# A change to a kernel

A Trainium2 kernel in raw Bass. Each change is traced through the code before it is run; then its result is given, and at the end why.

## The inputs

From the reference program:

~~~python
kernel_name = 'mk_seq_postln_d2_jaxref_r8_8f329f'
~~~

The reference program's inputs, by name, type and shape:

~~~text
L0_attn_x: float32 [2, 1024, 256]
L0_attn_w_qkv: float32 [256, 768]
L0_attn_w_out: float32 [256, 256]
L0_attn_ln_scale: float32 [16]
L0_attn_ln_bias: float32 [16]
L0_ffn_gate_w: float32 [2, 256]
L0_ffn_w_gate: float32 [2, 1024, 256]
L0_ffn_w_up: float32 [2, 1024, 256]
L0_ffn_w_down: float32 [2, 256, 1024]
L1_attn_Wq: float32 [256, 256]
L1_attn_bq: float32 [256]
L1_attn_Wk: float32 [256, 256]
L1_attn_bk: float32 [256]
L1_attn_Wv: float32 [256, 256]
L1_attn_bv: float32 [256]
L1_attn_Wo: float32 [256, 256]
L1_attn_bo: float32 [256]
L1_ffn_gate_w: float32 [256, 32]
L1_ffn_wg: float32 [32, 256, 96]
L1_ffn_wu: float32 [32, 256, 96]
L1_ffn_wd: float32 [32, 96, 256]
L1_ffn_sg: float32 [256, 192]
L1_ffn_su: float32 [256, 192]
L1_ffn_sd: float32 [192, 256]
~~~

## The kernel

This version passes the check below. Parts that the changes do not touch are left out, as marked.

~~~python
from contextlib import ExitStack
import numpy as np
import concourse.bass as bass
from concourse import mybir
F32 = mybir.dt.float32
F32R = mybir.dt.float32r
BF16 = mybir.dt.bfloat16
ALU = mybir.AluOpType
ACT = mybir.ActivationFunctionType
X_AXIS = mybir.AxisListType.X
XY_AXES = mybir.AxisListType.XY
P = 128
BATCH, SEQ, CH = 2, 1024, 256
TILES = SEQ // P
ALL_TILES = BATCH * TILES
KB = CH // P
BANK = 512
QCH = 512
EPS = 1e-5
WEIGHTS_AHEAD = 2
MASKED = -1e30
class Engine:
    def __init__(self, sem, one_by_one=False):
        self.sem, self.count, self.queue = sem, 0, []
        self.one_by_one = one_by_one
    def __call__(self, issue, *waits):
        if self.one_by_one and self.count:
            waits += ((self.sem, self.count),)
        self.count += 1
        self.queue.append((issue, tuple(flat(waits)), True))
        return (self.sem, self.count)
    def quiet(self, issue, *waits):
        self.queue.append((issue, tuple(flat(waits)), False))
    def play(self, eng):
        reached = {}
        for issue, waits, signals in self.queue:
            for sem, value in waits:
                if reached.get(sem, 0) < value:
                    eng.wait_ge(sem, value)
                    reached[sem] = value
            inst = issue(eng)
            if signals:
                inst.then_inc(self.sem, 1)
def flat(waits):
    for w in waits:
        if w is None:
            continue
        if isinstance(w, list):
            yield from flat(w)
        else:
            yield w
class Ring:
    def __init__(self, n):
        self.readers, self.at = [None] * n, 0
    def take(self):
        slot = self.at
        self.at = (self.at + 1) % len(self.readers)
        return slot, self.readers[slot]
    def give(self, slot, *tokens):
        self.readers[slot] = list(tokens)
def copy_on_pool(eng, out, in_):
    return eng.tensor_scalar(out, in_, 1.0, 0.0, ALU.mult, ALU.add)
class AttentionShape:
    def __init__(self, heads, softmax):
        self.heads, self.softmax = heads, softmax
        self.d = CH // heads
        self.rows = 32 if softmax else 64
        self.heads_per_group = P // self.rows
        self.groups = heads // self.heads_per_group
        self.quads = heads // 4
        self.groups_per_quad = 4 // self.heads_per_group
        self.v_row = heads * (self.d + 1) + 32
def build_program(nc, ins, out):
    ctx = ExitStack()
    with ctx:
        def sb(name, shape, dt=F32, stack=ctx):
            return stack.enter_context(nc.sbuf_tensor(name, shape, dt))
        def sem(name):
            return ctx.enter_context(nc.semaphore(name))
        pe, act, dve = (Engine(sem(f"{n}_done")) for n in ("pe", "act", "dve"))
        pool = Engine(sem("pool_done"), one_by_one=True)
        sync = Engine(None)
        def load(name, dst, src, *waits):
            s = sem(f"loaded_{name}")
            sync.quiet(lambda e: e.dma_start(dst, src).then_inc(s, 16), *waits)
            return (s, 16)
        def fence():
            return [(e.sem, e.count) for e in (pe, act, dve, pool)]
        psum = ctx.enter_context(nc.psum_tensor("psum", [P, 8 * BANK], F32))
        pairs = Ring(3)
        o_read = [None, None]
        x = sb("x", [P, ALL_TILES, CH])
        stage = sb("stage", [P, 3072])
        ident = sb("ident", [P, P])
        ident_bf = sb("ident_bf", [P, P], BF16)
        later = sb("later", [P, 2, P])
        later_bf = sb("later_bf", [P, 2, P], BF16)
        ln_stats = sb("ln_stats", [P, ALL_TILES, 6])
        ln_mean_var = sb("ln_mean_var", [P, ALL_TILES, 2])
        ln_sd = sb("ln_sd", [P, ALL_TILES])
        ln_rstd = sb("ln_rstd", [P, ALL_TILES])
        x_dram = ins["x"].rearrange("b (t p) c -> p (b t) c", p=P)
        out_dram = out.rearrange("b (t p) c -> p (b t) c", p=P)
        ident_in = load("ident", ident[:], ins["ident"])
        x_ready = [None] * (ALL_TILES // 4)
        for c in range(ALL_TILES // 4):
            x_ready[c] = load(f"x{c}", x[:, 4 * c:4 * c + 4, :], x_dram[:, 4 * c:4 * c + 4, :])
        later_in = load("later", later[:], ins["later"])
        mask_ready = [dve(lambda e: e.tensor_copy(ident_bf[:], ident[:]), ident_in),
                      dve(lambda e: e.tensor_copy(later_bf[:], later[:]), later_in)]
        def split(src, hi, lo, src_ready, free=None):
            t = pool(lambda e: copy_on_pool(e, hi, src), src_ready, free)
            return pool(lambda e: e.tensor_tensor(lo, src, hi.bitcast(F32), ALU.subtract), t)
        def products(dst, lhs, rhs, last=True, first=True):
            terms = []
            for (lh, ll), (rh, rl) in zip(lhs, rhs):
                terms += [(lh, rh), (lh, rl), (ll, rh)]
            return [(lambda e, a=a, b=b, s=first and i == 0, z=last and i == len(terms) - 1:
                     e.matmul(dst, a, b, start=s, stop=z)) for i, (a, b) in enumerate(terms)]
        def to_channels(src, hi, lo, src_ready, free):
            slot, slot_free = pairs.take()
# ... lines 122 to 135 left out
        def layernorm(c, ready):
# ... lines 137 to 148 left out
            return done[-1]
        def zero(dst, *waits):
            rows, n = dst.shape
            return act(lambda e: e.activation(dst, ident[0:rows, 0:1].to_broadcast([rows, n]), ACT.Copy, scale=0.0),
                       ident_in, *waits)
        stage_free = [None]
        def attention(layer, shape, start):
            s = ExitStack()
            H, d, R = shape.heads, shape.d, shape.rows
            HG = shape.heads_per_group
            def buf(name, sh, dt=F32):
                return sb(f"{name}{layer}", sh, dt, s)
# ... lines 161 to 180 left out
            ROTATING = 6
            def rotated(u, which):
                return probs[:, u // 2, 2 * (u % 2) + which, :]
            def masked_k(slot):
                return km[:, slot] if slot < 2 else xt[:, :].rearrange("p (h n) -> p h n", h=4)
            def pieces(rows, slot):
                return rows[:, slot, :].rearrange("p (t h f) -> p t h f", t=TILES, h=HG)
# ... lines 188 to 196 left out
                             wo_lo[:, :, :].rearrange("p k n -> p (k n)"), wo_in, start)
            stage_free[0] = wo_ready
            v_ones = pool(lambda e: e.memset(v[:], 1.0), start)
            rows_clear = [dve(lambda e: e.memset(q_rows[:].bitcast(F32), 0.0), start),
                          dve(lambda e: e.memset(k_rows[:].bitcast(F32), 0.0), start),
                          [zero(km[:, i, h, :], start) for i in range(2) for h in range(4)]]
            if shape.softmax:
                rows_clear.append(dve(lambda e: e.memset(
                    pieces(k_rows, 0)[:, :, :, 3 * d:3 * d + 2].bitcast(F32), 1.0), rows_clear[1]))
                neg_max = buf("neg_max", [P, 2, TILES, 4])
                flat_ao = ao[0:2].rearrange("p t n -> p (t n)")
                bias, bias_low = flat_ao[:, 0:4 * CH], flat_ao[:, 4 * CH:8 * CH]
                bias_rows = buf("bias_rows", [2, 4 * CH], F32R)
                pick = buf("pick", [2, 2])
                ones_f = buf("ones_f", [2, P])
                ones = buf("ones", [2, P], F32R)
                b_in = [load(f"bias{r}", bias[r:r + 1, :], ins["bias"].rearrange("(a n) -> a n", a=1), start)
                        for r in range(2)]
                b_in.append(load("pick", pick[:], ins["pick"], start))
                b = dve(lambda e: e.tensor_copy(bias_rows[:], bias), b_in)
                b = dve(lambda e: e.tensor_tensor(bias_low, bias, bias_rows[:].bitcast(F32), ALU.subtract), b)
                b = dve(lambda e: e.tensor_scalar(bias_low, bias_low, pick[:, 1:2], None, ALU.mult), b)
                b = dve(lambda e: e.scalar_tensor_tensor(bias_rows[:], bias_rows[:].bitcast(F32), pick[:, 0:1],
                                                         bias_low, ALU.mult, ALU.add), b)
                o = dve(lambda e: e.memset(ones_f[:], 1.0), start)
                bias_ready = [b, dve(lambda e: e.tensor_copy(ones[:], ones_f[:]), o)]
# ... lines 223 to 235 left out
            def x_to_channels(b, c, free):
                cols = slice(c * 512, (c + 1) * 512)
                return to_channels(lambda i: x[:, b * TILES + 4 * c + i, :], xt_hi[:, :, cols], xt_lo[:, :, cols],
                                   x_ready[2 * b + c], free)
            norms_due = []
            for b in range(BATCH):
# ... lines 242 to 246 left out
                def project(t):
                    slot, slot_free = pairs.take()
                    base = slot * 1024
                    cols = slice(t * P, (t + 1) * P)
                    first = True
                    for k in range(KB):
                        for a, w in ((xt_hi, w_hi), (xt_hi, w_lo), (xt_lo, w_hi)):
                            end = k == KB - 1 and a is xt_lo and not shape.softmax
                            pe.quiet(lambda e, a=a, w=w, k=k, f=first, z=end: e.matmul(
                                psum[:, base:base + 512], a[:, k, cols], w[:, k, 0:512], start=f, stop=z),
                                xt_done[t // 4], slot_free, w_ready)
                            mm = (lambda e, a=a, w=w, k=k, f=first, z=end: e.matmul(
                                psum[:, base + 512:base + 768], a[:, k, cols], w[:, k, 512:768], start=f, stop=z))
                            first = False
                            if end:
                                projected = pe(mm)
                            else:
                                pe.quiet(mm)
                    if shape.softmax:
                        pe.quiet(lambda e: e.matmul(psum[:, base:base + 512], ones[:], bias_rows[:, 0:512],
                                                    start=False, stop=True), bias_ready)
                        projected = pe(lambda e: e.matmul(psum[:, base + 512:base + 768], ones[:],
                                                          bias_rows[:, 512:768], start=False, stop=True))
                    vv = v[:, t, 0:H * (d + 1)].rearrange("p (h e) -> p h e", h=H)[:, :, 0:d]
                    v_out = act(lambda e: e.activation(
                        vv, psum[:, base + 512:base + 768].rearrange("p (h e) -> p h e", h=H), ACT.Copy),
                        projected, v_ones, before)
                    v_done.append(v_out)
                    u = t % ROTATING
                    pq = psum[:, base:base + 512].rearrange("p (s h e) -> p s h e", s=2, h=H)
                    ra = rotated(u, 0).rearrange("p (s h e) -> p s h e", s=2, h=H)
                    rb = rotated(u, 1).rearrange("p (s h e) -> p s h e", s=2, h=H)
                    h2 = d // 2
                    def table(tb, lo, hi):
                        return tb[:, t, :, lo:hi].unsqueeze(2).to_broadcast([P, 2, H, hi - lo])
                    free = [before, chain.get(("free", u))]
                    a1 = dve(lambda e: e.tensor_tensor(ra, pq, table(cos, 0, d), ALU.mult),
                             projected, cos_in, free)
                    dve(lambda e: e.tensor_tensor(rb[:, :, :, 0:h2], pq[:, :, :, h2:d], table(sin, 0, h2),
                                                  ALU.mult), sin_in)
                    b2 = dve(lambda e: e.tensor_tensor(rb[:, :, :, h2:d], pq[:, :, :, 0:h2],
                                                       table(sin, h2, d), ALU.mult))
                    pairs.give(slot, v_out, b2)
                    if shape.softmax:
                        done = dve(lambda e: e.tensor_tensor(qk[:, t].rearrange("p s (h e) -> p s h e", h=H),
                                                             ra, rb, ALU.add), b2)
                        qk_done[t] = done
                        chain["free", u] = done
                        return
                    ra2 = rotated(u, 0).rearrange("p (g e) -> p g e", e=d)
                    rb2 = rotated(u, 1).rearrange("p (g e) -> p g e", e=d)
                    m = mom[:, u]
                    r = dve(lambda e: e.tensor_tensor(rotated(u, 0), rotated(u, 0), rotated(u, 1), ALU.add), b2)
                    r = dve(lambda e: e.tensor_reduce(m[:, 0], ra2, X_AXIS, ALU.add), r)
                    r = dve(lambda e: e.tensor_scalar(m[:, 0], m[:, 0], 1.0 / d, None, ALU.mult), r)
                    r = dve(lambda e: e.tensor_tensor(ra2, ra2, m[:, 0].unsqueeze(2).to_broadcast([P, 2 * H, d]),
                                                      ALU.subtract), r)
                    chain["sq", t] = act(lambda e: e.activation(rb2, ra2, ACT.Square), r)
                def spread(t):
                    u = t % ROTATING
                    m = mom[:, u]
                    rb2 = rotated(u, 1).rearrange("p (g e) -> p g e", e=d)
                    r = dve(lambda e: e.tensor_reduce(m[:, 1], rb2, X_AXIS, ALU.add), chain["sq", t])
                    r = dve(lambda e: e.tensor_scalar(m[:, 1], m[:, 1], 1.0 / d, EPS, ALU.mult, ALU.add), r)
                    chain["sd", t] = act(lambda e: e.activation(m[:, 2], m[:, 1], ACT.Sqrt), r)
# ... lines 312 to 326 left out
                group_ready, qt_ready, km_ready = {}, {}, {}
                def cut_pieces(g, t0=0, t1=TILES, hurry=False):
                    for _ in cutting(g, t0, t1, hurry):
                        pass
                def cutting(g, t0=0, t1=TILES, hurry=False):
                    if t0 == 0:
                        group_ready[g] = [*q_taken.take(), None]
                    slot, free = group_ready[g][0:2]
                    hd = slice(g * HG * d, (g + 1) * HG * d)
                    def src(which):
                        return qk[:, t0:t1, which, hd].rearrange("p t (h e) -> p t h e", h=HG)
                    def put(rows, at):
                        return pieces(rows, slot if rows is q_rows else 0)[:, t0:t1, :, at * d:(at + 1) * d]
                    def copy(dst, src, *waits):
                        if hurry:
                            return act(lambda e: e.activation(dst, src, ACT.Copy), *waits)
                        return pool(lambda e: copy_on_pool(e, dst, src), *waits)
                    hi_at = ((0, 1), (0, 2))
                    lo_at = ((2,), (1,)) if shape.softmax else ((2, 3), (1, 3))
                    waits = [qk_done[t0:t1], rows_clear, free, k_read[t0 // 4:t1 // 4]]
                    done = []
                    for which, rows in ((0, q_rows), (1, k_rows)):
                        hi = copy(put(rows, hi_at[which][0]), src(which), waits)
                        low = (dve if hurry else pool)(lambda e, w=which, r=rows: e.tensor_tensor(
                            put(r, lo_at[w][0]), src(w), put(r, hi_at[w][0]).bitcast(F32), ALU.subtract),
                            hi, waits)
                        yield
                        hi = copy(put(rows, hi_at[which][1]), src(which), waits)
                        last = [hi, low]
                        if not shape.softmax:
                            last.append(copy(put(rows, 3), put(rows, lo_at[which][0]).bitcast(F32), low))
                        elif which == 0:
                            last.append((dve if hurry else pool)(lambda e: e.memset(
                                pieces(q_rows, slot)[:, t0:t1, :, 3 * d:3 * d + 2].bitcast(F32), 0.0), waits))
                        done.append(last)
                        if which == 0:
                            yield
                    group_ready[g][2] = done
                def turn_pieces(g, t0=0, t1=TILES):
                    slot, _, done = group_ready[g]
                    cols = slice(t0 * P, t1 * P)
                    def turn(rows, at, ready):
                        pair, pair_free = pairs.take()
                        for t in range(t0, t1):
                            tr = (lambda e, t=t: e.transpose(
                                psum[:, pair * 1024 + (t - t0) * P:pair * 1024 + (t - t0 + 1) * P],
                                rows[:, at, t * P:(t + 1) * P].bitcast(F32), ident[:]))
                            if t == t1 - 1:
                                turned = pe(tr)
                            else:
                                pe.quiet(tr, ready, pair_free)
                        return pair, psum[:, pair * 1024:pair * 1024 + (t1 - t0) * P], turned
                    if t0 == 0:
                        q_slot, q_free = (qt_taken[0] if shape.softmax else qt_taken).take()
                        qt_ready[g] = (q_slot, [q_free])
                    q_slot, q_ready = qt_ready[g]
                    pair, at, turned = turn(q_rows, slot, done[0])
                    q_out = act(lambda e, at=at: e.activation(qt[:, q_slot, cols], at, ACT.Copy),
                                turned, q_ready[0], before)
                    pairs.give(pair, q_out)
                    q_ready.append(q_out)
                    pair, at, turned = turn(k_rows, 0, done[1])
                    for half in range(t0 // 4, t1 // 4):
                        k_read[half] = turned
                    if not shape.softmax and t1 == TILES:
                        q_taken.give(slot, turned)
                    k_out = act(lambda e, at=at: e.activation(kt[:, cols], at, ACT.Copy),
                                turned, kt_read[t0 // 4:t1 // 4], before)
                    pairs.give(pair, k_out)
                    quad, part = divmod(g, shape.groups_per_quad)
                    if part == 0 and t0 == 0:
                        m_slot, m_free = km_taken.take()
                        km_ready[quad] = [m_slot, m_free]
                    m_slot, m_free = km_ready[quad][0:2]
                    for h in range(HG):
                        r = slice(h * R, (h + 1) * R)
                        m_out = pool(lambda e, h=h, r=r: copy_on_pool(
                            e, masked_k(m_slot)[r, part * HG + h, cols], kt[r, cols]), k_out, m_free, rows_clear)
                    km_ready[quad].append(m_out)
                    for half in range(t0 // 4, t1 // 4):
                        kt_read[half] = m_out
                max_done = {}
                def max_units(g):
                    units = []
                    for i in range(TILES):
                        w = (i + 1) * P
                        per = 4 if w <= 256 else 2 if w <= 512 else 1
                        for h0 in range(0, 4, per):
                            units.append((i, w, h0, per))
                    return units
                def max_unit(g, unit):
                    i, w, h0, n = unit
                    slot, slot_free = pairs.take()
                    base = slot * 1024
                    q_slot, q_ready = qt_ready[g]
                    keys = masked_k(km_ready[g][0])
                    waits = [slot_free, q_ready, km_ready[g][2:], mask_ready]
                    q_cols = qt[:, q_slot, i * P:(i + 1) * P]
                    if w <= 256:
                        per, part, stride = 512 // w, w, w
                    elif w <= 512:
                        per, part, stride = 1, w, 512
                    else:
                        per, part, stride = 1, w // 2, 512
                    halves = w // part
                    for h in range(h0, h0 + n, per):
                        for c0 in range(0, w, part):
                            at = base + ((h - h0) * halves + c0 // part) * stride
                            last = c0 + part == w
                            pe.quiet(lambda e, h=h, at=at, c0=c0, z=not last: e.matmul(
                                psum[:, at:at + per * part].rearrange("p (h n) -> p h n", h=per), q_cols,
                                keys[:, h:h + per, c0:c0 + part], start=True, stop=z), waits)
                            if last:
                                dst = psum[:, at:at + per * part].rearrange(
                                    "p (h n) -> p h n", h=per)[:, :, part - P:part]
                                mm = (lambda e, dst=dst: e.matmul(
                                    dst, ident_bf[:], later_bf[:, 0, :].unsqueeze(1).to_broadcast([P, per, P]),
                                    start=False, stop=True))
                                if h == h0 + n - per:
                                    scored = pe(mm)
                                else:
                                    pe.quiet(mm)
                    view = psum[:, base:base + n * halves * stride].rearrange(
                        "p (h s n) -> p h s n", h=n, s=halves)[:, :, :, 0:part]
                    m = dve(lambda e: e.tensor_reduce(neg_max[:, g % 2, i, h0:h0 + n], view, XY_AXES, ALU.max,
                                                      negate=True), scored, max_done.get(("read", g - 2)), before)
                    pairs.give(slot, m)
                    max_done[g, i] = m
                    if i == TILES - 1 and h0 == 3:
                        qt_taken[0].give(q_slot, scored)
                def cut_max(g, half):
                    slot = group_ready[g][0]
                    t0, t1 = half * 4, half * 4 + 4
                    nm = neg_max[:, g % 2, t0:t1, :].unsqueeze(3)
                    at = pieces(q_rows, slot)[:, t0:t1, :, 3 * d:3 * d + 1]
                    at_lo = pieces(q_rows, slot)[:, t0:t1, :, 3 * d + 1:3 * d + 2]
                    m = pool(lambda e: copy_on_pool(e, at, nm), max_done[g, t1 - 1])
                    m = pool(lambda e: e.tensor_tensor(at_lo, nm, at.bitcast(F32), ALU.subtract), m)
                    if half:
                        max_done["read", g] = m
                    max_done["cut", g, half] = m
                def turn_max(g, half):
                    slot, m = group_ready[g][0], max_done["cut", g, half]
                    t0, t1 = half * 4, half * 4 + 4
                    pair, pair_free = pairs.take()
                    for t in range(t0, t1):
                        tr = (lambda e, t=t: e.transpose(
                            psum[:, pair * 1024 + (t - t0) * P:pair * 1024 + (t - t0 + 1) * P],
                            q_rows[:, slot, t * P:(t + 1) * P].bitcast(F32), ident[:]))
                        if t == t1 - 1:
                            turned = pe(tr)
                        else:
                            pe.quiet(tr, m, pair_free)
                    if half:
                        q_taken.give(slot, turned)
                    if half == 0:
                        q_slot, q_free = qt_taken[1].take()
                        qt_ready["max", g] = [q_slot, q_free]
                    q_slot, q_free = qt_ready["max", g][0:2]
                    q_out = act(lambda e: e.activation(qt[:, 2 + q_slot, half * 512:(half + 1) * 512],
                                                       psum[:, pair * 1024:pair * 1024 + 512], ACT.Copy),
                                turned, q_free, before)
                    pairs.give(pair, q_out)
                    qt_ready["max", g].append(q_out)
                weighed = []
                o_turn = {}
                def weigh(step):
                    quad, c, key, q0, w, slot, ready = step
                    bank = (6 + c) * BANK
                    bank_free = o_read[c] if key == 0 else None
                    for h in range(4):
                        at = (4 * quad + h) * (d + 1)
                        mm = (lambda e, h=h, at=at: e.matmul(
                            psum[32 * h:32 * h + 32, bank + q0:bank + QCH], v[:, key, at:at + 32],
                            probs[:, slot, h, 0:w], start=(key == 0), stop=(key == 4 * c + 3)))
                        if h == 3:
                            done = pe(mm)
                        else:
                            pe.quiet(mm, ready, bank_free, v_done)
                    p_taken.give(slot, done)
                    if key == 4 * c + 3:
                        if c == 0:
                            o_turn[quad] = list(oc_taken.take())
                        oc, oc_free = o_turn[quad][0:2]
                        o_out = act(lambda e: e.activation(o_cols[:, oc, c * QCH:(c + 1) * QCH],
                                                           psum[:, bank:bank + QCH], ACT.Copy), done, oc_free)
                        o_turn[quad].append(o_out)
                        o_read[c] = o_out
                def weights_step(quad, c, key):
                    j = key - 4 * c
                    q0 = max(j, 0) * P
                    w = QCH - q0
                    per = 2 if w > 256 else 4
                    keys = masked_k(km_ready[quad][0])
                    masks = j >= 0 and shape.softmax
                    p_slot, p_free = p_taken.take()
                    ready = []
                    for h0 in range(0, 4, per):
                        slot, slot_free = pairs.take()
                        base = slot * 1024
                        early = max(0, 256 - w)
                        stride = 512 if per == 2 else w + early
                        for h in range(h0, h0 + per):
                            if shape.softmax:
                                q_slot, q_ready = 2 + qt_ready["max", quad][0], qt_ready["max", quad][2 + c]
                            else:
                                q_slot, q_ready = qt_ready[2 * quad + h // 2]
                            at = base + (h - h0) * stride
                            mm = (lambda e, h=h, at=at, q_slot=q_slot: e.matmul(
                                psum[:, at:at + early + w], keys[:, h, key * P:(key + 1) * P],
                                qt[:, q_slot, c * QCH + q0 - early:(c + 1) * QCH], start=True, stop=not masks))
                            if masks:
                                pe.quiet(mm, slot_free, q_ready, km_ready[quad][2:])
                                mm = (lambda e, at=at: e.matmul(psum[:, at + early:at + early + P], ident_bf[:], later_bf[:, 1, :],
                                                                start=False, stop=True))
                            if h == h0 + per - 1:
                                scored = pe(mm, q_ready)
                            else:
                                pe.quiet(mm, slot_free, q_ready, km_ready[quad][2:])
                        view = psum[:, base:base + per * stride].rearrange("p (h n) -> p h n", h=per)[
                            :, :, early:early + w]
                        dst = probs[:, p_slot, h0:h0 + per, 0:w]
                        t = act(lambda e, view=view, dst=dst: e.activation(
                            dst, view, ACT.Exp if shape.softmax else ACT.Square), scored, p_free, qk_done)
                        pairs.give(slot, t)
                        if not shape.softmax:
                            where = pool if (key + h0 // 2) % 4 == 3 and j < 0 else dve
                            t = where(lambda e, dst=dst: e.tensor_tensor(dst, dst, dst, ALU.mult), t)
                        ready.append(t)
                    if j >= 0 and not shape.softmax:
                        dst = probs[:, p_slot, :, 0:P]
                        ready.append(pool(lambda e: e.affine_select(
                            out=dst, in_=dst, compare_op=ALU.is_ge, fill=0.0, base=0,
                            pattern=[[0, 4], [1, P]], channel_multiplier=-1), ready[:]))
                    if key == 4 * c + 3 and c == 1:
                        km_taken.give(km_ready[quad][0], scored)
                        if shape.softmax:
                            qt_taken[1].give(qt_ready["max", quad][0], scored)
                        else:
                            for g in (2 * quad, 2 * quad + 1):
                                qt_taken.give(qt_ready[g][0], scored)
                    weighed.append((quad, c, key, q0, w, p_slot, ready))
                    if len(weighed) > WEIGHTS_AHEAD:
                        weigh(weighed.pop(0))
                def normalize(quad, t0=0, t1=TILES):
                    while weighed and weighed[0][0] == quad and weighed[0][1] * 4 < t1:
                        weigh(weighed.pop(0))
                    oc = o_turn[quad][0]
                    pair, pair_free = pairs.take()
                    for t in range(t0, t1):
# ... lines 577 to 581 left out
                        else:
                            pe.quiet(tr, o_turn[quad][2:], pair_free)
                    if t1 == TILES:
                        oc_taken.give(oc, turned)
                    o = psum[:, pair * 1024:pair * 1024 + (t1 - t0) * P].rearrange("p (t h e) -> p t h e", t=t1 - t0, h=4)
                    rcp = o_rcp[:, quad % 2, t0:t1].unsqueeze(3)
                    r = dve(lambda e: e.reciprocal(rcp, o[:, :, :, d:d + 1]), turned, before)
                    dst = ao[:, t0:t1, quad * 4 * d:(quad + 1) * 4 * d].rearrange("p t (h e) -> p t h e", h=4)
                    done = dve(lambda e: e.tensor_tensor(
                        dst, o[:, :, :, 0:d], rcp.to_broadcast([P, t1 - t0, 4, d]), ALU.mult), r)
# ... lines 592 to 594 left out
                def turn_out(c, ready):
                    cols = slice(c * 512, (c + 1) * 512)
                    turned_out[c] = to_channels(lambda i: ao[:, 4 * c + i, :], xt_hi[:, :, cols], xt_lo[:, :, cols],
                                                ready, (pe.sem, pe.count))
                def project_out(c):
                    slot, slot_free = pairs.take()
                    base = slot * 1024
                    for i in range(4):
                        dst = psum[:, base + i * CH:base + (i + 1) * CH]
                        tk = slice((4 * c + i) * P, (4 * c + i + 1) * P)
                        todo = products(dst, [(xt_hi[:, k, tk], xt_lo[:, k, tk]) for k in range(KB)],
                                        [(wo_hi[:, k, :], wo_lo[:, k, :]) for k in range(KB)],
                                        last=not shape.softmax)
                        if shape.softmax:
                            todo.append(lambda e, dst=dst: e.matmul(dst, ones[:], bias_rows[:, 3 * CH:4 * CH],
                                                                    start=False, stop=True))
                        for mm in todo[:-1]:
                            pe.quiet(mm, turned_out[c], slot_free, wo_ready)
                        projected = pe(todo[-1])
                    g = 2 * b + c
                    xs = x[:, 4 * g:4 * g + 4, :].rearrange("p t n -> p (t n)")
                    added = dve(lambda e: e.tensor_tensor(xs, psum[:, base:base + 1024], xs, ALU.add),
                                projected, x_ready[g])
                    pairs.give(slot, added)
                    x_ready[g] = added
                    norms_due.append(g)
                HALF = TILES // 2
                def first_max(i0, i1):
                    for unit in max_units(0):
                        if i0 <= unit[0] < i1:
                            max_unit(0, unit)
                for t in range(TILES + 2):
                    if t < TILES:
                        project(t)
                    if not shape.softmax:
                        if 1 <= t <= TILES:
                            spread(t - 1)
                        if 2 <= t:
                            scale(t - 2)
                    if not shape.softmax and t == HALF + 3:
                        for g in (0, 1):
                            cut_pieces(g, 0, HALF, hurry=True)
                            turn_pieces(g, 0, HALF)
                    if shape.softmax and t == HALF + 1:
                        cut_pieces(0, 0, HALF, hurry=True)
                        turn_pieces(0, 0, HALF)
                    if shape.softmax and HALF + 1 < t < TILES:
                        first_max(2 * (t - HALF - 2), 2 * (t - HALF - 1))
                projected_all = (pe.sem, pe.count)
                while norms_due:
                    g = norms_due.pop()
# ... lines 646 to 655 left out
                else:
                    for g in (0, 1):
                        cut_pieces(g, HALF, TILES, hurry=True)
                        turn_pieces(g, HALF, TILES)
                for quad in range(shape.quads):
                    steps = [(c, key) for c in range(SEQ // QCH) for key in range(4 * c + 4)]
                    between = []
                    if quad:
                        between.append((3, lambda q=quad - 1: normalize(q)))
                    if shape.softmax:
                        between.append((0, lambda q=quad: cut_max(q, 1)))
                        between.append((2, lambda q=quad: turn_max(q, 1)))
                        if quad + 2 < shape.quads:
                            between.append((4, lambda q=quad + 2: cut_pieces(q)))
                            between.append((9, lambda q=quad + 2: turn_pieces(q)))
                        if quad + 1 < shape.quads:
                            units = max_units(quad + 1)
                            for n, unit in enumerate(units):
                                between.append((0.5 + n * 11.5 / len(units),
                                                lambda q=quad + 1, unit=unit: max_unit(q, unit)))
                            between.append((7, lambda q=quad + 1: cut_max(q, 0)))
                            between.append((10, lambda q=quad + 1: turn_max(q, 0)))
                    elif quad + 1 < shape.quads:
                        for g, at in ((2 * quad + 2, 0), (2 * quad + 3, 4)):
                            parts = cutting(g)
                            for n in range(4):
                                between.append((at + n, lambda parts=parts: next(parts, None)))
                            between.append((at + 4.5, lambda g=g: turn_pieces(g)))
                    if quad == shape.quads - 1:
# ... lines 685 to 688 left out
                    for n, (c, key) in enumerate(steps):
                        while between and between[0][0] <= n:
                            between.pop(0)[1]()
                        weights_step(quad, c, key)
# ... lines 693 to 708 left out
        def experts(layer, start, groups, n_experts):
            s = ExitStack()
            def buf(name, sh, dt=F32):
                return sb(f"{name}{layer}", sh, dt, s)
            T = BATCH * SEQ
# ... lines 714 to 724 left out
            E = n_experts
# ... lines 726 to 729 left out
            def weight_work(n):
# ... lines 731 to 733 left out
                def bring():
# ... lines 735 to 744 left out
                    for dst, src in srcs.values():
                        w_loads[1] += 16
                        sync.quiet(lambda e, dst=dst, src=src: e.dma_start(dst, src).then_inc(w_loads[0], 16),
                                   stage_free[0])
                    box["in"] = (w_loads[0], w_loads[1])
                work = [bring]
                for i, name in enumerate(("gate", "up", "down")):
                    rows = width if name == "down" else P
                    n_cols = tiles * CH if name == "down" else KB * cols
                    def cut(which, i=i, name=name, rows=rows, n_cols=n_cols):
                        src = stage[0:rows, i * 1024:i * 1024 + n_cols]
                        hi, lo = (p[0:rows, box["slot"], 0:n_cols] for p in parts[name])
                        if which == 0:
                            box["t"] = pool(lambda e: copy_on_pool(e, hi, src), box["in"], box["free"], start)
                        else:
                            box["t"] = pool(lambda e: e.tensor_tensor(lo, src, hi.bitcast(F32), ALU.subtract),
                                            box["t"])
                            w_state[n, name] = (box["slot"], box["t"])
                            if name == "down":
                                stage_free[0] = box["t"]
# ... lines 765 to 776 left out
            ROUTER_BANKS = (2 * BANK, 5 * BANK)
# ... lines 778 to 822 left out
            else:
                TOP_K = 6
# ... lines 825 to 831 left out
                F = groups[0][0]
# ... lines 833 to 882 left out
            OUT = 6 * BANK
# ... lines 884 to 935 left out
                        def weights(name, k):
                            at = k * width * tiles + j * width
                            return tuple(p[:, w_slot, at:at + width] for p in parts[name])
# ... lines 939 to 989 left out
        def _(eng):
            sync.play(eng)
            eng.wait_ge(stored, 16 * (ALL_TILES // 4))
        block.tensor(pe.play)
        block.scalar(act.play)
        block.vector(dve.play)
        block.gpsimd(pool.play)
def rope_tables(base_freqs, angles, scale):
    c = np.cos(angles.astype(np.float64))
    s = np.sin(angles.astype(np.float64))
    cos = np.concatenate([c, c], -1)
    sin = np.concatenate([-s, s], -1)
    both = [np.stack([t * scale, t], 1).astype(np.float32) for t in (cos, sin)]
    return [np.ascontiguousarray(t.reshape(TILES, P, 2, -1).transpose(1, 0, 2, 3)) for t in both]
def constants(n_experts, expert_width):
    f32 = np.float32
    d0, d1 = CH // 16, CH // 32
    t = np.arange(SEQ, dtype=f32)
    inv0 = (1.0 / f32(10000.0) ** (np.arange(0, d0, 2, dtype=f32) / f32(d0))).astype(f32)
    cos0, sin0 = rope_tables(inv0, t[:, None] * inv0[None, :], 1.0)
    theta = (f32(10000.0) ** (-np.arange(0, d1, 2, dtype=f32) / f32(d1))).astype(f32)
    temporal = np.floor((np.arange(SEQ) // 72).astype(f32) * 0.5).astype(f32)
    angles = (t[:, None] * theta).astype(np.float64) + (temporal[:, None] * theta).astype(np.float64)
    cos1, sin1 = rope_tables(theta, angles, 1.0 / np.sqrt(d1))
    i = np.arange(P)
    return {
        "ident": np.eye(P, dtype=f32),
        "later": np.stack([np.where(i[None, :] > i[:, None], f32(MASKED), f32(0)),
                           np.where(i[None, :] < i[:, None], f32(MASKED), f32(0))], 1),
        "pick": np.eye(2, dtype=f32),
        "pick_f": np.tile(np.repeat(np.eye(n_experts, dtype=f32), expert_width, axis=1), (2, 1)),
        "cos0": cos0, "sin0": sin0, "cos1": cos1, "sin1": sin1,
    }
def kernel(**inputs):
    import concourse.bacc as bacc
    from concourse.bass_utils import run_bass_kernel_spmd
    a = {k: np.asarray(v) for k, v in inputs.items()}
    width = a["L1_ffn_wd"].shape[0] * a["L1_ffn_wd"].shape[1]
    def by_channel(w):
        return w.transpose(1, 0, 2).reshape(CH, -1)
    arrays = {
# ... lines 1031 to 1036 left out
        "down0": a["L0_ffn_w_down"].transpose(0, 2, 1).reshape(-1, CH),
        "wqkv1": np.concatenate([a["L1_attn_Wq"].T, a["L1_attn_Wk"].T, a["L1_attn_Wv"].T], 1),
        "wo1": a["L1_attn_Wo"].T,
        "bias": np.concatenate([a["L1_attn_bq"], a["L1_attn_bk"], a["L1_attn_bv"], a["L1_attn_bo"]]),
# ... lines 1041 to 1048 left out
    for name, value in arrays.items():
        value = np.ascontiguousarray(value)
        feeds[f"in_{name}"] = value
        ins[name] = nc.dram_tensor(f"in_{name}", value.shape, mybir.dt.from_np(value.dtype),
                                   kind="ExternalInput").ap()
    out = nc.dram_tensor("out", (BATCH, SEQ, CH), F32, kind="ExternalOutput").ap()
# ... lines 1055 to 1058 left out
~~~

## The check

Each version is built for the chip and then run in the instruction-level simulator with its race detector on. The run must end, and the outputs must be finite and agree with the reference within bounds. A version can fail by a data race, a semaphore race, a deadlock, NaN or inf, wrong values, a read of memory that it has not written, or a refusal by the build. The simulator fills memory that was never written with NaN and refuses most reads of bytes that still belong to an earlier tile. The race detector takes semaphore waits and drains, with what follows from them, as order. Queue order serves between TensorE's matmuls and transposes, except in the row-tile case below; on another engine it does not order a compute instruction's write after an earlier compute instruction's read, whatever the distance. It also counts as data races, when nothing orders them, two engines on one PSUM bank and 32-partition quadrant, reads included; two matmuls from different row tiles of one tiling mode into one bank and quadrant; and two Pool instructions in which different Q7 cores both read or both write the same 16 partitions, the cores being counted from each operand's start partition. A wait on an engine's compute instruction covers its earlier compute instructions. Most reads of SBUF or PSUM bytes last written under another tensor's name are refused, padding included.

## Change 1, to the kernel above

~~~diff
--- before.py
+++ after.py
@@ -31,6 +31,12 @@
         return (self.sem, self.count)
     def quiet(self, issue, *waits):
         self.queue.append((issue, tuple(flat(waits)), False))
+    def mark_last(self):
+        issue, waits, signals = self.queue[-1]
+        if not signals:
+            self.count += 1
+            self.queue[-1] = (issue, waits, True)
+        return self.count
     def play(self, eng):
         reached = {}
         for issue, waits, signals in self.queue:
@@ -203,7 +209,8 @@
             if shape.softmax:
                 rows_clear.append(dve(lambda e: e.memset(
                     pieces(k_rows, 0)[:, :, :, 3 * d:3 * d + 2].bitcast(F32), 1.0), rows_clear[1]))
-                neg_max = buf("neg_max", [P, 2, TILES, 4])
+                neg_max = buf("neg_max", [P, 2, 2, TILES, 4])
+                no_keys_before = dve(lambda e: e.memset(neg_max[:, :, 1, 0, :], -MASKED), start)
                 flat_ao = ao[0:2].rearrange("p t n -> p (t n)")
                 bias, bias_low = flat_ao[:, 0:4 * CH], flat_ao[:, 4 * CH:8 * CH]
                 bias_rows = buf("bias_rows", [2, 4 * CH], F32R)
@@ -406,65 +413,66 @@
                     for half in range(t0 // 4, t1 // 4):
                         kt_read[half] = m_out
                 max_done = {}
-                def max_units(g):
+                def max_units(t0=0, t1=TILES):
                     units = []
-                    for i in range(TILES):
-                        w = (i + 1) * P
+                    for i in range(t0, t1):
+                        if i % 2 == 0:
+                            units.append((i, None, None))
+                        w = i * P
                         per = 4 if w <= 256 else 2 if w <= 512 else 1
-                        for h0 in range(0, 4, per):
-                            units.append((i, w, h0, per))
+                        units += [(i, h0, per) for h0 in range(0, 4, per) if w]
                     return units
                 def max_unit(g, unit):
-                    i, w, h0, n = unit
+                    i, h0, n = unit
                     slot, slot_free = pairs.take()
                     base = slot * 1024
                     q_slot, q_ready = qt_ready[g]
                     keys = masked_k(km_ready[g][0])
-                    waits = [slot_free, q_ready, km_ready[g][2:], mask_ready]
-                    q_cols = qt[:, q_slot, i * P:(i + 1) * P]
-                    if w <= 256:
-                        per, part, stride = 512 // w, w, w
-                    elif w <= 512:
-                        per, part, stride = 1, w, 512
+                    waits = [slot_free, q_ready, km_ready[g][2:], mask_ready, max_done.get(("cut", g - 2))]
+                    def score(tile, at, heads, k0, k1, masked=False):
+                        dst = psum[:, at:at + (k1 - k0) * len(heads)].rearrange("p (h n) -> p h n", h=len(heads))
+                        pe.quiet(lambda e: e.matmul(dst, qt[:, q_slot, tile * P:(tile + 1) * P],
+                                                    keys[:, heads[0]:heads[-1] + 1, k0:k1],
+                                                    start=True, stop=not masked), waits)
+                    if h0 is None:
+                        for u in range(2):
+                            tile, at = i + u, base + u * 512
+                            score(tile, at, range(4), tile * P, (tile + 1) * P, masked=True)
+                            scored = pe(lambda e, at=at: e.matmul(
+                                psum[:, at:at + 512].rearrange("p (h n) -> p h n", h=4), ident_bf[:],
+                                later_bf[:, 0, :].unsqueeze(1).to_broadcast([P, 4, P]), start=False, stop=True))
+                        view = psum[:, base:base + 1024].rearrange("p (t h n) -> p t h n", t=2, h=4)
+                        m = dve(lambda e: e.tensor_reduce(neg_max[:, g % 2, 0, i:i + 2, :], view, X_AXIS, ALU.max,
+                                                          negate=True), scored, before)
                     else:
-                        per, part, stride = 1, w // 2, 512
-                    halves = w // part
-                    for h in range(h0, h0 + n, per):
-                        for c0 in range(0, w, part):
-                            at = base + ((h - h0) * halves + c0 // part) * stride
-                            last = c0 + part == w
-                            pe.quiet(lambda e, h=h, at=at, c0=c0, z=not last: e.matmul(
-                                psum[:, at:at + per * part].rearrange("p (h n) -> p h n", h=per), q_cols,
-                                keys[:, h:h + per, c0:c0 + part], start=True, stop=z), waits)
-                            if last:
-                                dst = psum[:, at:at + per * part].rearrange(
-                                    "p (h n) -> p h n", h=per)[:, :, part - P:part]
-                                mm = (lambda e, dst=dst: e.matmul(
-                                    dst, ident_bf[:], later_bf[:, 0, :].unsqueeze(1).to_broadcast([P, per, P]),
-                                    start=False, stop=True))
-                                if h == h0 + n - per:
-                                    scored = pe(mm)
-                                else:
-                                    pe.quiet(mm)
-                    view = psum[:, base:base + n * halves * stride].rearrange(
-                        "p (h s n) -> p h s n", h=n, s=halves)[:, :, :, 0:part]
-                    m = dve(lambda e: e.tensor_reduce(neg_max[:, g % 2, i, h0:h0 + n], view, XY_AXES, ALU.max,
-                                                      negate=True), scored, max_done.get(("read", g - 2)), before)
+                        w = i * P
+                        per, part, stride = (512 // w, w, w) if w <= 256 else (1, w, 512) if w <= 512 else (1, w // 2, 512)
+                        halves = w // part
+                        for h in range(h0, h0 + n, per):
+                            for k0 in range(0, w, part):
+                                score(i, base + ((h - h0) * halves + k0 // part) * stride, range(h, h + per),
+                                      k0, k0 + part)
+                        scored = (pe.sem, pe.mark_last())
+                        view = psum[:, base:base + n * halves * stride].rearrange(
+                            "p (h s n) -> p h s n", h=n, s=halves)[:, :, :, 0:part]
+                        m = dve(lambda e: e.tensor_reduce(neg_max[:, g % 2, 1, i, h0:h0 + n], view, XY_AXES, ALU.max,
+                                                          negate=True), scored, before)
                     pairs.give(slot, m)
-                    max_done[g, i] = m
                     if i == TILES - 1 and h0 == 3:
                         qt_taken[0].give(q_slot, scored)
+                    max_done[g] = m
                 def cut_max(g, half):
                     slot = group_ready[g][0]
                     t0, t1 = half * 4, half * 4 + 4
-                    nm = neg_max[:, g % 2, t0:t1, :].unsqueeze(3)
+                    nm = neg_max[:, g % 2, 0, t0:t1, :]
+                    m = dve(lambda e: e.tensor_tensor(nm, nm, neg_max[:, g % 2, 1, t0:t1, :], ALU.min),
+                            max_done[g], no_keys_before)
+                    nm = nm.unsqueeze(3)
                     at = pieces(q_rows, slot)[:, t0:t1, :, 3 * d:3 * d + 1]
                     at_lo = pieces(q_rows, slot)[:, t0:t1, :, 3 * d + 1:3 * d + 2]
-                    m = pool(lambda e: copy_on_pool(e, at, nm), max_done[g, t1 - 1])
+                    m = pool(lambda e: copy_on_pool(e, at, nm), m)
                     m = pool(lambda e: e.tensor_tensor(at_lo, nm, at.bitcast(F32), ALU.subtract), m)
-                    if half:
-                        max_done["read", g] = m
-                    max_done["cut", g, half] = m
+                    max_done["cut", g] = max_done["cut", g, half] = m
                 def turn_max(g, half):
                     slot, m = group_ready[g][0], max_done["cut", g, half]
                     t0, t1 = half * 4, half * 4 + 4
@@ -534,17 +542,18 @@
                             at = base + (h - h0) * stride
                             mm = (lambda e, h=h, at=at, q_slot=q_slot: e.matmul(
                                 psum[:, at:at + early + w], keys[:, h, key * P:(key + 1) * P],
-                                qt[:, q_slot, c * QCH + q0 - early:(c + 1) * QCH], start=True, stop=not masks))
-                            if masks:
-                                pe.quiet(mm, slot_free, q_ready, km_ready[quad][2:])
-                                mm = (lambda e, at=at: e.matmul(psum[:, at + early:at + early + P], ident_bf[:], later_bf[:, 1, :],
-                                                                start=False, stop=True))
+                                qt[:, q_slot, c * QCH + q0 - early:(c + 1) * QCH], start=True, stop=True))
                             if h == h0 + per - 1:
-                                scored = pe(mm, q_ready)
+                                last_scores = scored = pe(mm, q_ready)
                             else:
                                 pe.quiet(mm, slot_free, q_ready, km_ready[quad][2:])
                         view = psum[:, base:base + per * stride].rearrange("p (h n) -> p h n", h=per)[
                             :, :, early:early + w]
+                        if masks:
+                            diag = psum[:, base:base + per * stride].rearrange("p (h n) -> p h n", h=per)[
+                                :, :, early:early + P]
+                            scored = dve(lambda e, diag=diag, per=per: e.tensor_tensor(
+                                diag, diag, later[:, 1, :].unsqueeze(1).to_broadcast([P, per, P]), ALU.add), scored, later_in)
                         dst = probs[:, p_slot, h0:h0 + per, 0:w]
                         t = act(lambda e, view=view, dst=dst: e.activation(
                             dst, view, ACT.Exp if shape.softmax else ACT.Square), scored, p_free, qk_done)
@@ -559,12 +568,12 @@
                             out=dst, in_=dst, compare_op=ALU.is_ge, fill=0.0, base=0,
                             pattern=[[0, 4], [1, P]], channel_multiplier=-1), ready[:]))
                     if key == 4 * c + 3 and c == 1:
-                        km_taken.give(km_ready[quad][0], scored)
+                        km_taken.give(km_ready[quad][0], last_scores)
                         if shape.softmax:
-                            qt_taken[1].give(qt_ready["max", quad][0], scored)
+                            qt_taken[1].give(qt_ready["max", quad][0], last_scores)
                         else:
                             for g in (2 * quad, 2 * quad + 1):
-                                qt_taken.give(qt_ready[g][0], scored)
+                                qt_taken.give(qt_ready[g][0], last_scores)
                     weighed.append((quad, c, key, q0, w, p_slot, ready))
                     if len(weighed) > WEIGHTS_AHEAD:
                         weigh(weighed.pop(0))
@@ -620,9 +629,8 @@
                     norms_due.append(g)
                 HALF = TILES // 2
                 def first_max(i0, i1):
-                    for unit in max_units(0):
-                        if i0 <= unit[0] < i1:
-                            max_unit(0, unit)
+                    for unit in max_units(i0, i1):
+                        max_unit(0, unit)
                 for t in range(TILES + 2):
                     if t < TILES:
                         project(t)
@@ -669,7 +677,7 @@
                             between.append((4, lambda q=quad + 2: cut_pieces(q)))
                             between.append((9, lambda q=quad + 2: turn_pieces(q)))
                         if quad + 1 < shape.quads:
-                            units = max_units(quad + 1)
+                            units = max_units()
                             for n, unit in enumerate(units):
                                 between.append((0.5 + n * 11.5 / len(units),
                                                 lambda q=quad + 1, unit=unit: max_unit(q, unit)))
~~~

### Trace

1. The hunks in order.
- `mark_last` turns the newest queue entry into a signalling one and adds 1 to `count`.
- `neg_max` grows from [P,2,8,4] to [P,2,2,8,4]. `no_keys_before` fills plane 1, tile 0 with 1e30.
- `max_units`/`max_unit` now use one masked unit per pair of tiles (plane 0) and unmasked units over the earlier keys (plane 1). The neg_max WAR wait moves from DVE to PE.
- `cut_max` gains a DVE min of the two planes, and `max_done` is re-keyed.
- `weights_step` replaces the bf16 mask matmul by a DVE add of `later[:, 1, :]` in PSUM. `last_scores` keeps the PE token.
- `first_max` and the main loop call the new `max_units`.

2. `mark_last`: the queue is `pe.queue`, and the call follows the `score` loop, whose final entry is a quiet matmul. The tuple keeps its waits, signals becomes True, and `play` adds `then_inc`. The lambda returns the matmul. MATMULs complete in program order per the Trainium skill's TensorE page, so the last one covers the unit. Count and increments agree.

3. Units: pairs at i=0,2,4,6 make 4. For i=0, w=0 gives none. i=1 (w=128) gives 1, i=2 (256) gives 1, i=3 (384) gives 2, i=4 (512) gives 2, and i=5,6,7 give 4 each. The total is 22. Coverage: tile i gets its own 128 keys in plane 0 and keys 0..i*128 in plane 1.

4. First trip, (0,None,None), columns counted from `base`: u=0 writes columns 0..511 and u=1 writes 512..1023, each [P,4,128] in one bank, start=True. The mask matmul then adds over the same 512 columns with start=False. The view [P,2,4,128] reduced over X gives [P,2,4], matching `neg_max[:, g % 2, 0, i:i + 2, :]`. One accumulation group per bank is open.

5. Middle trip, (2,0,4): w=256, per=2. h=0 goes to base and h=2 to base+2*256=base+512, so one matmul per bank. (3,0,2): w=384, columns 0..383 of each bank, and the view slices 0:384. Last trip, (7,3,1): w=896, part=448, two banks; the view 0:448 leaves out unwritten columns. At i=7, h0=3 the `qt_taken[0].give` fires once, after the final score. No stale column is read.

6. Do the closures in `score` bind late? `dst, tile, heads, k0, k1` are locals of each `score` call, and `at=at` is bound in the mask lambda. `view`, `i`, `h0` belong to one `max_unit` call. These hold.

7. Is the tile pair available in `first_max`? At t=6 it is (0,2) and at t=7 it is (2,4). `turn_pieces(0, 0, HALF)` at t=5 turned tiles 0..3 and appended to `q_ready` and `km_ready`. Pairs (0,1) and (2,3) stay within columns 0..511. The second-half calls are in left-out lines.

8. WAR on `neg_max`: reduces for g write plane bytes that Pool and the min read for g-2. The removed wait was ("read", g-2) on DVE. Now each `score` waits `max_done.get(("cut", g - 2))`, the Pool token of the last subtraction. Its half-1 value is set at step 0 of quad g-2, and units of g are emitted in quad g-1. DVE waits on `scored`, so order runs Pool, PE, DVE. That Pool instruction itself followed the min, so the min's reads are covered too. For g<2 in the second batch the key is absent, as the old one was, and `before` remains on the reduce.

9. Does `max_done[g]` cover tiles 0..3 when `cut_max(g, 0)` runs at position 7? Unit 5, the last for tile 3, sits at 0.5+5*11.5/22=3.1. The token is the newest DVE reduce, and a wait on it covers earlier ones. Later reduces write tiles 4..7, disjoint from the min's tiles 0..3. Half 1 of g at quad g step 0 follows unit 21, at 11.5. Ordered.

10. First read of plane 1, tile 0: the memset writes `neg_max[:, :, 1, 0, :]` for both parities, `cut_max` waits `no_keys_before`, and no reduce writes tile 0 of plane 1, so 1e30 survives both batches. min(-m_diag, 1e30) is -m_diag, and elsewhere min(-a,-b) = -max(a,b). The min writes plane 0 only. Values hold.

11. `cut_max` closure: the DVE lambda names `nm`, and `nm = nm.unsqueeze(3)` rebinds it before `play` runs. At issue the operands are out [P,4,4,1], in0 [P,4,4,1], in1 [P,4,4]. Is that a failure? All three name 16 elements per partition in the same (tile, head) order, and the trailing dimension of size 1 changes no address. It fits three free dimensions. Whether the builder or simulator insists on equal ranks is not shown; the Trainium skill does not say. This stays an open risk. The Pool lambdas want the unsqueezed form and get it.

12. `q_rows` columns 3d and 3d+1 are written by Pool after the transposes that read them: Pool waits the min, which waits the reduces, then PE scores, then `q_ready`, an ACT copy that waited the transposes. The order remains.

13. `weights_step` with masks: `scored` is the PE token after all heads of the pair, and DVE adds at early:early+128. For w=128: early=128, stride=256, four heads over 1024 columns; diag is 128..255 of each, the true queries. For w=512: early=0, stride=512, per=2. `later` is [P,2,P], and its broadcast [P,per,P] matches diag. Output is fp32 in PSUM with one PSUM input, legal for VectorE. `later_in` is waited.

14. Removed waits: the old quiet matmul for the last head carried `slot_free` and `km_ready`. The last head now waits `q_ready` only, but per is 2 or 4, so an earlier quiet matmul of that group carries both on the same queue. ACT waits the DVE token, which followed PE, and `pairs.give(slot, t)` gives the ACT token. No two engines meet in one bank. The next user starts with start=True, so the has_written bits do not matter.

15. Ring releases use `last_scores`, a PE token set in every trip, covering reads of `km` and `qt`. The DVE token would also have covered them. Each wait names a token issued earlier in program construction, so no wait cycle appears.

16. Space: `neg_max` grows 256 bytes per partition; the total cannot be formed. Each added semaphore increment has its own value, so no alias arises.

17. Weighing: addresses, values and orders all close. The riskiest new access is the reduce into `neg_max` without its own Pool wait, closed by `max_done.get(("cut", g - 2))` in the scores' waits. The remaining doubt is the rank difference left by rebinding `nm`, which would show as a build refusal if ranks are compared. The printed lines support a forecast of a pass.

Verdict before the run: it passes the check (chance of passing: 71 in 100).

### Result

The version passed the check.

## Why change 1 passed

A near version produced NaN or inf:

~~~text
NonfiniteError: dt.float32@psum_set+2048:[[4096, 128], [1, 1024]]_acted has 1 nonfinite elements, 0.000762939453125%
~~~

From that version to this one (the hunks that bear on the fault; 2 others are left out):

~~~diff
--- before.py
+++ after.py
@@ -100,6 +100,6 @@
         ident = sb("ident", [P, P])
         ident_bf = sb("ident_bf", [P, P], BF16)
-        later = sb("later", [P, P])
-        later_bf = sb("later_bf", [P, P], BF16)
+        later = sb("later", [P, 2, P])
+        later_bf = sb("later_bf", [P, 2, P], BF16)
         ln_stats = sb("ln_stats", [P, ALL_TILES, 6])
         ln_mean_var = sb("ln_mean_var", [P, ALL_TILES, 2])
@@ -527,4 +527,5 @@
                     per = 2 if w > 256 else 4
                     keys = masked_k(km_ready[quad][0])
+                    masks = j >= 0 and shape.softmax
                     p_slot, p_free = p_taken.take()
                     ready = []
@@ -544,9 +545,14 @@
                                 qt[:, q_slot, c * QCH + q0 - early:(c + 1) * QCH], start=True, stop=True))
                             if h == h0 + per - 1:
-                                scored = pe(mm, q_ready)
+                                last_scores = scored = pe(mm, q_ready)
                             else:
                                 pe.quiet(mm, slot_free, q_ready, km_ready[quad][2:])
                         view = psum[:, base:base + per * stride].rearrange("p (h n) -> p h n", h=per)[
                             :, :, early:early + w]
+                        if masks:
+                            diag = psum[:, base:base + per * stride].rearrange("p (h n) -> p h n", h=per)[
+                                :, :, early:early + P]
+                            scored = dve(lambda e, diag=diag, per=per: e.tensor_tensor(
+                                diag, diag, later[:, 1, :].unsqueeze(1).to_broadcast([P, per, P]), ALU.add), scored, later_in)
                         dst = probs[:, p_slot, h0:h0 + per, 0:w]
                         t = act(lambda e, view=view, dst=dst: e.activation(
@@ -557,5 +563,5 @@
                             t = where(lambda e, dst=dst: e.tensor_tensor(dst, dst, dst, ALU.mult), t)
                         ready.append(t)
-                    if j >= 0:
+                    if j >= 0 and not shape.softmax:
                         dst = probs[:, p_slot, :, 0:P]
                         ready.append(pool(lambda e: e.affine_select(
@@ -1017,5 +1023,6 @@
     return {
         "ident": np.eye(P, dtype=f32),
-        "later": np.where(i[None, :] > i[:, None], f32(MASKED), f32(0)),
+        "later": np.stack([np.where(i[None, :] > i[:, None], f32(MASKED), f32(0)),
+                           np.where(i[None, :] < i[:, None], f32(MASKED), f32(0))], 1),
         "pick": np.eye(2, dtype=f32),
         "pick_f": np.tile(np.repeat(np.eye(n_experts, dtype=f32), expert_width, axis=1), (2, 1)),
~~~

The easiest place to break is the diagonal block in `weights_step`. The maximum carried in `q_rows` is taken over permitted keys only. A later key's score minus that maximum has no upper bound, so `ACT.Exp` can overflow on it.

This version masks first. DVE adds `later[:, 1, :]` to `diag` in PSUM and rebinds `scored`, so the activation waits for that add. Rows are keys and columns are queries, and the constant puts `MASKED` where `i[None, :] < i[:, None]`, which is a key after its query.

The near version had no mask before `ACT.Exp`. It zeroed those entries afterwards with `affine_select` under `if j >= 0:`. That cleans the result, but the activation had already produced a nonfinite value. Its message names `psum_set+2048` with 1024 columns, which is slot 2 (`base = slot * 1024`). The percentage is 1 of 128 × 1024 = 131072 elements. A contiguous 1024-column view fits a softmax step of `w` 512 or 256; the message does not name the step, so a diagonal one is likely.

The deciding rule comes from the check, which refuses NaN or inf on the way, and from the code's order of mask and exponential.

On a chip. No chip run of this version is shown, and a pass in the simulator leaves that open.

The trace in hindsight. The forecast was right. Steps 13 and 14 decided it: `diag` lands on the true queries and the activation waits for the DVE token. Neither says why the mask must precede `ACT.Exp`, so the overflow risk was never named; step 17 gave `neg_max` as the riskiest access instead. Step 9's "follows unit 21" rests on left-out lines: 0.5 + 21 × 11.5 / 22 = 11.48 exceeds the last step index, 11, so the printed loop never pops that unit. Step 7 left the second-half calls to unprinted lines and said so. The pass settles step 11's doubt: this build and simulator accept [P,4,4,1] operands beside [P,4,4].

To carry over. When a causal mask moves around an exponential whose maximum covers only permitted keys, check that the mask is added before the exponential and that the activation waits for it; zeroing afterwards leaves the overflow in place.
